# A change to a kernel

A Trainium2 kernel in Tile. Each change is traced through the code before it is run; then its result is given, and at the end why.

## The inputs

From the reference program:

~~~python
kernel_name = 'mk_seq_postln_d1_jaxref_r8_14a54f'
~~~

The reference program's inputs, by name, type and shape:

~~~text
L0_attn_hidden_states: float32 [2, 512, 512]
L0_attn_Wq: float32 [512, 4096]
L0_attn_Wk: float32 [512, 1024]
L0_attn_Wv: float32 [512, 1024]
L0_attn_Wo: float32 [4096, 512]
L0_ffn_W_base: float32 [512, 512]
L0_ffn_b_base: float32 [512]
L0_ffn_W_router: float32 [8, 512]
L0_ffn_b_router: float32 [8]
L0_ffn_lora_A: float32 [8, 512, 16]
L0_ffn_lora_B: float32 [8, 16, 512]
~~~

## The kernel

This version passes the check below.

~~~python
from contextlib import ExitStack, nullcontext
import concourse.bass as bass
import concourse.tile as tile
from concourse import bass_isa, mybir
from concourse.masks import make_identity
from concourse._compat import with_exitstack
F32 = mybir.dt.float32
F32R = mybir.dt.float32r
F16 = mybir.dt.float16
I32 = mybir.dt.int32
BF16 = mybir.dt.bfloat16
AF = mybir.ActivationFunctionType
ALU = mybir.AluOpType
AX = mybir.AxisListType
P = 128
NB, S, HID = 2, 512, 512
NT = S // P
KC = HID // P
NG = 8
HPG = 4
NE, NR = 8, 16
NL = NE * NR + NE
NRAW = 10
NQ = 6
SCALE = float(P) ** -0.5
NEG = -1.0e30
BIG = 3.0e38
EPS = 1e-5
TOP = 14
CUT = 2.0**-24
@with_exitstack
def kernel_body(
    ctx: ExitStack,
    tc: tile.TileContext,
    x: bass.AP,
    xt: bass.AP,
    wq: bass.AP,
    wk: bass.AP,
    wv: bass.AP,
    wo: bass.AP,
    w_base: bass.AP,
    lar_in: bass.AP,
    bias_in: bass.AP,
    lora_b: bass.AP,
    out: bass.AP,
):
    nc = tc.nc
    const = ctx.enter_context(tc.tile_pool(name="const", bufs=1))
    sb = ctx.enter_context(tc.tile_pool(name="sb", bufs=1))
    ps = ctx.enter_context(tc.tile_pool(name="ps", bufs=1, space=bass.MemoryType.PSUM))
    x_rows = x.rearrange("b (t p) d -> (b t) p d", p=P)
    out_rows = out.rearrange("b (t p) d -> (b t) p d", p=P)
    warm = const.tile([P, S], BF16, tag="warm", name="warm")
    nc.vector.memset(warm, 0.0)
    wps = ps.tile([P, S], F32, tag="PV", name="wps", bufs=1)
    for j in range(6):
        nc.tensor.matmul(wps, warm[:, :P], warm, start=True, stop=True)
    ident = const.tile([P, P], F32, tag="ident", name="ident")
    make_identity(nc, ident)
    mask = const.tile([P, S], F32, tag="mask", name="mask")
    nc.gpsimd.memset(mask, 0.0)
    nc.gpsimd.affine_select(
        out=mask[:, S - P : S], in_=mask[:, S - P : S], pattern=[[-1, P]],
        compare_op=ALU.is_ge, fill=NEG, base=0, channel_multiplier=1,
    )
    cmh = const.tile([P, 1], F32, tag="cmh", name="cmh")
    nc.gpsimd.memset(cmh, -0.5)
    acc = {}
    def f(ap):
        return ap.bitcast(F32)
    hist = []
    def sync_load(dst, src):
        with tc.issue_after(hist[-2]) if len(hist) > 1 else nullcontext():
            return nc.sync.dma_start(dst, src)
    def sync_transpose(dst, src):
        hist.append(nc.sync.dma_start_transpose(dst, src).ins)
    def load_raw(src, name):
        raw = sb.tile([P, 512], F32, tag="raw", name=f"raw_{name}", bufs=NRAW)
        sync_load(raw, src if len(src.shape) == 2 else src.rearrange("p a c -> p (a c)"))
        return raw
    def split(hi, lo, view):
        nc.gpsimd.tensor_scalar(hi, view, 1.0, 1.0, ALU.mult, ALU.mult)
        nc.gpsimd.tensor_tensor(lo, view, f(hi), ALU.subtract)
    def split16(hi, lo, view, by, fast=False):
        if fast:
            nc.scalar.activation(hi, view, AF.Copy, scale=by)
        nc.gpsimd.tensor_scalar(view, view, by, 1.0, ALU.mult, ALU.mult)
        if not fast:
            nc.gpsimd.tensor_scalar(hi, view, 1.0, 1.0, ALU.mult, ALU.mult)
        nc.gpsimd.tensor_tensor(lo, view, hi, ALU.subtract)
    def amax(dst, view):
        nc.vector.tensor_reduce(dst, view, AX.X, ALU.max, apply_absolute_value=True)
    def scales(sc, mx, n, name):
        al = sb.tile([P, 8], F32, tag="al", name=f"al{name}", bufs=2)
        nc.gpsimd.partition_all_reduce(al[:, :n], mx, P, bass_isa.ReduceOp.max)
        nc.vector.tensor_scalar(
            sc[:, 1, :n].bitcast(I32), al[:, :n].bitcast(I32), 0x7F800000, None, ALU.bitwise_and
        )
        nc.vector.tensor_scalar(sc[:, 0, :n], sc[:, 1, :n], 2.0**-46, 2.0**-TOP, ALU.max, ALU.mult)
        nc.vector.reciprocal(sc[:, 1, :n], sc[:, 0, :n])
        return sc
    W, SC = {}, {}
    def source(g, j):
        if j < 4:
            return wq[g * HPG + j]
        if j < 6:
            return (wk, wv)[j - 4][g]
        r0 = (g * HPG + j - 6) * P
        return wo[r0 : r0 + P, :]
    def w_tile(g, j):
        shape = [P, 2, KC, P] if j < 6 else [P, 2, HID]
        tag, bufs = ("w", 12) if j < 6 else ("wo", 8)
        W[(g, j)] = sb.tile(shape, F16, tag=tag, name=f"w{g}_{j}", bufs=bufs)
        return [W[(g, j)][:, q].rearrange("p a c -> p (a c)") if j < 6 else W[(g, j)][:, q] for q in range(2)]
    def prepare(g, js):
        raws = [load_raw(source(g, j), f"{g}_{j}") for j in js]
        yield
        name = f"{g}_{js[0]}"
        rows = js[0] >= 6
        mx = sb.tile([P, 8], F32, tag="mx", name=f"mx{name}", bufs=2)
        for k, (j, raw) in enumerate(zip(js, raws)):
            j = k + 1 if rows else j
            amax(mx[:, j : j + 1], raw)
            if k % 2:
                yield
        sc = sb.tile([P, 2, 8], F32, tag="sc", name=f"sc{name}", bufs=8)
        if rows:
            amax(mx[:, 0:1], mx[:, 1:5])
        scales(sc, mx[:, : 1 if rows else 6], 1 if rows else 6, name)
        SC[(g, rows)] = sc
        yield
        for k, (j, raw) in enumerate(zip(js, raws)):
            j = 0 if rows else j
            split16(*w_tile(g, js[k]), raw, sc[:, 1, j : j + 1], g == 0)
            if k % 2:
                yield
    def run(gen):
        for _ in gen:
            pass
    xT, XS, CK = {}, {}, {}
    def load_xT(b, tag, bufs):
        raws = []
        for c in range(KC):
            raw = sb.tile([P, S], F32, tag=tag, name=f"xraw{b}_{c}_{tag}", bufs=bufs)
            if b == 0 and tag == "acc" and c % 2:
                nc.scalar.dma_start(raw, xt[b, :, c, :])
            else:
                sync_load(raw, xt[b, :, c, :])
            raws.append(raw)
        return raws
    def halves(tags, name, shape):
        return [sb.tile(shape, F32R, tag=t, name=f"{name}{q}", bufs=n) for q, (t, n) in enumerate(tags)]
    def split32(hi, lo, view, engine):
        nc.scalar.copy(hi, view)
        engine.tensor_tensor(lo, view, f(hi), ALU.subtract)
    def x_factors(b, sc, col):
        xs = sb.tile([P, 4], F32, tag=f"xs{b}", name=f"xs{b}")
        t = sc[:, 0, col : col + 1]
        nc.vector.tensor_scalar(xs[:, 0:1], t, t, -SCALE * 2.0**48, ALU.mult, ALU.mult)
        nc.vector.tensor_scalar(xs[:, 1:2], t, 2.0**24, None, ALU.mult)
        XS[b] = (xs[:, 0:1], xs[:, 1:2], sc[:, 1, col : col + 1])
        ck = sb.tile([P, 8], F32, tag=f"ck{b}", name=f"ck{b}")
        nc.vector.tensor_scalar(
            ck[:, :6], SC[(0, False)][:, 1, :6], sc[:, 1, col : col + 1], CUT, ALU.mult, ALU.mult
        )
        CK[b] = ck
    def convert_x(b):
        raws = load_xT(b, "raw", NRAW)
        yield
        xT[b] = sb.tile([P, 2, KC, S], F16, tag=f"xT{b}", name=f"xT{b}")
        for c in range(KC):
            split16(xT[b][:, 0, c, :], xT[b][:, 1, c, :], raws[c], XS[b][2], True)
            if c % 2:
                yield
    def load_x(b):
        for t in range(b * NT, b * NT + NT):
            acc[t] = sb.tile([P, HID], F32, tag="acc", name=f"acc{t}", bufs=8)
            sync_load(acc[t], x_rows[t])
    def mm3(dst, pairs, first=True, last=True):
        n = len(pairs)
        for j, (a, b) in enumerate(pairs):
            nc.tensor.matmul(dst, a, b, start=first and j == 0, stop=last and j == n - 1)
    def cut_psum(hi, lo, psrc, by):
        nc.scalar.activation(hi, psrc, AF.Copy, scale=by)
        nc.vector.scalar_tensor_tensor(lo, psrc, by, hi, ALU.mult, ALU.subtract)
    KT, QT, VT, LM = {}, {}, {}, {}
    WR, XR = {}, {}
    def project(dst, g, b, j):
        pairs = []
        for c in range(KC):
            if g:
                w2, x2 = W[(g, j)], xT[b]
                wh, wl, xh, xl = w2[:, 0, c, :], w2[:, 1, c, :], x2[:, 0, c, :], x2[:, 1, c, :]
            else:
                wh, wl, xh, xl = (a[:, c, :] for a in (*WR[j], *XR[b]))
            pairs += [(wh, xh), (wh, xl), (wl, xh)]
        mm3(dst, pairs)
    def cut(b, g, j):
        return CUT if g else CK[b][:, j : j + 1]
    def factors(g, b):
        lm = sb.tile([P, 8], F32, tag="lm", name=f"lm{g}_{b}", bufs=3)
        sc = SC[(g, False)]
        nc.vector.tensor_scalar(lm[:, 4:5], sc[:, 0, 4:5], XS[b][0], None, ALU.mult)
        nc.vector.tensor_scalar(lm[:, 0:4], sc[:, 0, 0:4], lm[:, 4:5], -(2.0**-80), ALU.mult, ALU.min)
        LM[(g, b)] = lm
    def pj(name, tag="pj"):
        return ps.tile([P, S], F32, tag=tag, name=name, bufs={"pj": 2, "S": 4}.get(tag, 1))
    def mul_k(g, b, tag="pj"):
        pk = pj(f"pk{g}_{b}", tag)
        project(pk, g, b, 4)
        return pk
    def end_k(g, b, pk):
        k2 = sb.tile([P, 2, S], F16, tag="K", name=f"k{g}_{b}", bufs=2)
        cut_psum(k2[:, 0, :], k2[:, 1, :], pk, cut(b, g, 4))
        KT[(g, b)] = k2
    def mul_q(g, b, h, tag="pj"):
        pq = pj(f"pq{g}_{b}_{h}", tag)
        project(pq, g, b, h)
        return pq
    def end_q(g, b, h, pq):
        q2 = sb.tile([P, 2, S], F16, tag="Q", name=f"q{g}_{b}_{h}", bufs=NQ)
        cut_psum(q2[:, 0, :], q2[:, 1, :], pq, cut(b, g, h))
        QT[(g, b, h)] = q2
    def mul_v(g, b, tag="pj"):
        pv = pj(f"pvp{g}_{b}", tag)
        project(pv, g, b, 5)
        return pv
    def end_v(g, b, pv):
        v2 = sb.tile([P, 2, S], F16, tag="V2", name=f"v2{g}_{b}")
        cut_psum(v2[:, 0, :], v2[:, 1, :], pv, cut(b, g, 5))
        vt = sb.tile([P, 2 * NT, P], F16, tag="VT", name=f"vt{g}_{b}", bufs=2)
        sync_transpose(vt, v2.rearrange("p a s -> p (a s)"))
        VT[(g, b)] = vt
    def proj(g, b, j):
        if j == 4:
            factors(g, b)
            end_k(g, b, mul_k(g, b))
        elif j == 5:
            end_v(g, b, mul_v(g, b))
        else:
            end_q(g, b, j, mul_q(g, b, j))
    PT = {}
    def unit_a(g, b, i):
        n = P * (i + 1)
        k2, lm = KT[(g, b)], LM[(g, b)]
        phl = sb.tile([P, 2, HPG, n], F16, tag="PHL", name=f"phl{g}_{b}_{i}", bufs=2)
        es = []
        st = sb.tile([P, 4, HPG], F32, tag="ast", name=f"ast{g}_{b}_{i}", bufs=3)
        for h in range(HPG):
            q2 = QT[(g, b, h)]
            sc = ps.tile([P, S], F32, tag="S", name=f"s{g}_{b}_{i}_{h}", bufs=4)
            qs = slice(i * P, (i + 1) * P)
            mm3(sc[:, :n], [
                (q2[:, 0, qs], k2[:, 0, :n]),
                (q2[:, 0, qs], k2[:, 1, :n]),
                (q2[:, 1, qs], k2[:, 0, :n]),
            ])
            nc.vector.tensor_tensor_reduce(
                out=sc[:, :n], in0=sc[:, :n], in1=mask[:, S - n :], scale=lm[:, h : h + 1], scalar=BIG,
                op0=ALU.add, op1=ALU.min, accum_out=st[:, 0, h : h + 1],
            )
            nc.scalar.activation(
                sc[:, :n], sc[:, :n], AF.Exp, bias=st[:, 0, h : h + 1], scale=-1.0, accum_out=st[:, 1, h : h + 1]
            )
            es.append(sc)
            if h % 2 == 0:
                continue
            nc.vector.reciprocal(st[:, 2, h - 1 : h + 1], st[:, 1, h - 1 : h + 1])
            rec = st[:, 2, h - 1 : h + 1]
            nc.vector.scalar_tensor_tensor(st[:, 3, h - 1 : h + 1], rec, 32768.0, rec, ALU.mult, ALU.max)
            for j in (h - 1, h):
                cut_psum(phl[:, 0, j, :], phl[:, 1, j, :], es[j][:, :n], st[:, 3, j : j + 1])
        pt = sb.tile([P, 2, HPG, i + 1, P], F16, tag="PT", name=f"pt{g}_{b}_{i}", bufs=2)
        sync_transpose(
            pt.rearrange("p a h t q -> p (a h t) q"), phl.rearrange("p a h n -> p (a h n)")
        )
        PT[(g, b, i)] = pt
    OT = {}
    def unit_b(g, b, i):
        vt = VT[(g, b)]
        pt = PT.pop((g, b, i))
        pv = ps.tile([P, HPG, P], F32, tag="PV", name=f"pv{g}_{b}_{i}")
        pairs = []
        for kt in range(i + 1):
            vh, vl = vt[:, kt, :], vt[:, NT + kt, :]
            pairs += [(vh, pt[:, 0, :, kt, :]), (vh, pt[:, 1, :, kt, :]), (vl, pt[:, 0, :, kt, :])]
        mm3(pv, pairs)
        o2 = sb.tile([P, 2, HPG, P], F16, tag="O", name=f"o{g}_{b}_{i}", bufs=2)
        cut_psum(o2[:, 0], o2[:, 1], pv, 2.0**-15)
        OT[(g, b, i)] = o2
    def out_factor(g, b):
        lm = LM[(g, b)]
        nc.vector.tensor_scalar(
            lm[:, 7:8], SC[(g, False)][:, 0, 5:6], XS[b][1], SC[(g, True)][:, 0, 0:1], ALU.mult, ALU.mult
        )
    def unit_c(g, b, i, first):
        o2 = OT.pop((g, b, i))
        if first:
            out_factor(g, b)
        pw = ps.tile([P, HID], F32, tag="wo", name=f"pw{g}_{b}_{i}", bufs=1)
        pairs = []
        for h in range(HPG):
            w2 = W[(g, 6 + h)]
            pairs += [(o2[:, 0, h, :], w2[:, 0, :]), (o2[:, 0, h, :], w2[:, 1, :]), (o2[:, 1, h, :], w2[:, 0, :])]
        mm3(pw, pairs)
        a = acc[b * NT + i]
        nc.vector.scalar_tensor_tensor(a, pw, LM[(g, b)][:, 7:8], a, ALU.mult, ALU.add)
    F = {}
    def ffn_setup():
        base = [sb.tile([P, KC, HID], F32R, tag=f"base{q}", name=f"base{q}") for q in range(2)]
        for c in range(KC):
            split(base[0][:, c, :], base[1][:, c, :], load_raw(w_base[:, c, :], f"base{c}"))
            yield
        lar = sb.tile([P, KC, NL], F32, tag="lar", name="lar")
        sync_load(lar, lar_in)
        F["base"], F["lar"] = base, lar
        lb = sb.tile([P, 2, HID], F32R, tag="lorab", name="lorab")
        split(lb[:, 0, :], lb[:, 1, :], load_raw(lora_b, "lorab"))
        F["lb"] = lb
        bias = sb.tile([P, HID + NE], F32, tag="ffnbias", name="ffnbias")
        sync_load(bias, bias_in.broadcast_to([P, HID + NE]))
        F["bias"] = bias
        kk = sb.tile([P, NE], F32, tag="karr", name="karr")
        for e in range(NE):
            nc.gpsimd.memset(kk[:, e : e + 1], float(e + 1))
        F["k"] = kk
    def behind(engine):
        return tc.issue_after(next(i for i in reversed(nc.cur_bb.bb.instructions) if i.engine == engine))
    def layernorm(dst, src, name, tail):
        st = sb.tile([P, 12], F32, tag="lnst", name=f"ln{name}", bufs=2)
        nc.vector.bn_stats(st[:, 0:6], src)
        nc.vector.bn_aggr(st[:, 6:8], st[:, 0:6])
        nc.vector.tensor_scalar(st[:, 9:10], st[:, 7:8], EPS, None, ALU.add)
        with tc.high_priority():
            nc.gpsimd.tensor_tensor(st[:, 8:9], st[:, 9:10], cmh, ALU.pow)
        yield
        with nullcontext() if tail else behind(mybir.EngineType.DVE):
            nc.vector.tensor_scalar(dst, src, st[:, 6:7], st[:, 8:9], ALU.subtract, ALU.mult)
    def ffn(t, tail):
        base, lar, lb, bias, kk = F["base"], F["lar"], F["lb"], F["bias"], F["k"]
        a = acc[t]
        yield from layernorm(a, a, f"a{t}", tail)
        px = ps.tile([P, KC, P], F32, tag="S" if tail else "wo", name=f"px{t}", bufs=4 if tail else 1)
        for c in range(KC):
            nc.tensor.transpose(px[:, c, :], a[:, c * P : (c + 1) * P], ident)
        xf = sb.tile([P, KC, P], F32, tag="xf", name=f"xf{t}")
        x2 = sb.tile([P, 2, KC, P], F32R, tag="x2", name=f"x2{t}")
        nc.scalar.copy(xf, px)
        nc.scalar.copy(x2[:, 0], px)
        nc.vector.tensor_tensor(x2[:, 1], px, f(x2[:, 0]), ALU.subtract)
        nc.gpsimd.tensor_tensor(a, a, bias[:, :HID], ALU.add)
        yield
        pb = ps.tile([P, NL], F32, tag="S" if tail else "pj", name=f"pb{t}", bufs=4 if tail else 2)
        mm3(pb, [(xf[:, c, :], lar[:, c, :]) for c in range(KC)])
        def base_part():
            pa = ps.tile([P, HID], F32, tag="pj", name=f"pa{t}", bufs=2)
            pairs = []
            for c in range(KC):
                xh, xl = x2[:, 0, c, :], x2[:, 1, c, :]
                pairs += [(xh, base[0][:, c, :]), (xh, base[1][:, c, :]), (xl, base[0][:, c, :])]
            mm3(pa, pairs, last=False)
            return pa
        if tail:
            pa = base_part()
        r = sb.tile([P, 6, NE], F32, tag="rt", name=f"rt{t}", bufs=2)
        s = sb.tile([P, 4], F32, tag="rs", name=f"rs{t}", bufs=2)
        z, zs, zc, sup, tmp, w = (r[:, j, :] for j in range(6))
        nc.vector.tensor_tensor(z, pb[:, NE * NR :], bias[:, HID:], ALU.add)
        nc.vector.max(zs, z)
        nc.vector.tensor_tensor_scan(zc, zs, zs, 0.0, ALU.add, ALU.bypass)
        nc.vector.tensor_tensor(tmp, zs, kk, ALU.mult)
        nc.vector.scalar_tensor_tensor(sup, tmp, 1.0, zc, ALU.add, ALU.is_gt, accum_out=s[:, 0:1])
        nc.vector.scalar_tensor_tensor(tmp, kk, s[:, 0:1], zc, ALU.is_equal, ALU.mult, accum_out=s[:, 1:2])
        nc.vector.reciprocal(s[:, 3:4], s[:, 0:1])
        nc.vector.tensor_scalar(s[:, 2:3], s[:, 1:2], -1.0, s[:, 3:4], ALU.add, ALU.mult)
        nc.vector.tensor_scalar(w, z, s[:, 2:3], 0.0, ALU.subtract, ALU.max)
        hw = sb.tile([P, NE, NR], F32, tag="hw", name=f"hw{t}")
        nc.vector.tensor_tensor(
            hw, pb[:, : NE * NR].rearrange("p (e r) -> p e r", e=NE),
            w.unsqueeze(2).broadcast_to([P, NE, NR]), ALU.mult,
        )
        yield
        ph = ps.tile([P, P], F32, tag="S" if tail else "wo", name=f"phw{t}", bufs=4 if tail else 1)
        nc.tensor.transpose(ph, hw.rearrange("p e r -> p (e r)"), ident)
        h2 = sb.tile([P, 2, P], F32R, tag="h2", name=f"h2{t}")
        nc.scalar.copy(h2[:, 0, :], ph)
        nc.vector.tensor_tensor(h2[:, 1, :], ph, f(h2[:, 0, :]), ALU.subtract)
        yield
        if not tail:
            pa = base_part()
        mm3(pa, [(h2[:, 0, :], lb[:, 0, :]), (h2[:, 0, :], lb[:, 1, :]), (h2[:, 1, :], lb[:, 0, :])], first=False)
        nc.vector.tensor_tensor(a, a, pa, ALU.add)
        y = sb.tile([P, HID], F32, tag="y", name=f"y{t}", bufs=2)
        yield from layernorm(y, a, f"b{t}", tail)
        nc.sync.dma_start(out_rows[t], y)
        yield
    live = []
    def step_ffn(one=False):
        for gen in live[:1] if one else live[::-1]:
            if next(gen, "end") == "end":
                live.remove(gen)
    groups = [(g, b) for g in range(NG - 2) for b in range(NB)]
    groups += [(g, b) for b in range(NB) for g in (NG - 2, NG - 1)]
    starts = {g: groups.index((g, 0)) for g in range(NG)}
    units = [(g, b, i if (g, b) != groups[-1] else NT - 1 - i) for g, b in groups for i in range(NT)]
    JS = (4, 0, 1, 5, 2, 3)
    x0 = load_xT(0, "acc", 8)
    w0 = {}
    for j in JS:
        w0[j] = load_raw(source(0, j), f"0_{j}")
    x1 = load_xT(1, "acc", 8)
    XR[0] = halves((("base0", 1), ("base1", 1)), "xr0", [P, KC, S])
    XR[1] = halves((("xr0", 1), ("xr1", 1)), "xr1", [P, KC, S])
    def split_w0(j, engine):
        WR[j] = halves((("w", 12), ("w", 12)), f"wr{j}_", [P, KC, P])
        split32(*(a.rearrange("p a c -> p (a c)") for a in WR[j]), w0[j], engine)
    parked = {}
    split_w0(4, nc.gpsimd)
    for c in range(KC):
        split32(*(a[:, c, :] for a in XR[0]), x0[c], nc.vector)
    parked[4] = mul_k(0, 0, "pj")
    for j, tag, engine in (
        (0, "pj", nc.vector), (1, "PV", nc.gpsimd), (5, "wo", nc.vector), (2, "S", nc.gpsimd), (3, "S", nc.gpsimd)
    ):
        split_w0(j, engine)
        parked[j] = mul_v(0, 0, tag) if j == 5 else mul_q(0, 0, j, tag)
    mx = sb.tile([P, 16], F32, tag="mx0", name="mx0")
    for c in range(KC):
        amax(mx[:, 8 + c : 9 + c], x0[c])
    amax(mx[:, 6:7], mx[:, 8:12])
    for j in JS:
        amax(mx[:, j : j + 1], w0[j])
    sc = sb.tile([P, 2, 8], F32, tag="sc0", name="sc0")
    SC[(0, False)] = scales(sc, mx[:, :7], 7, "0")
    x_factors(0, sc, 6)
    factors(0, 0)
    end_k(0, 0, parked[4])
    end_q(0, 0, 0, parked[0])
    end_q(0, 0, 1, parked[1])
    end_v(0, 0, parked[5])
    end_q(0, 0, 2, parked[2])
    end_q(0, 0, 3, parked[3])
    for c in range(KC):
        split32(*(a[:, c, :] for a in XR[1]), x1[c], nc.vector if c % 2 else nc.gpsimd)
        amax(mx[:, 12 + c : 13 + c], x1[c])
    amax(mx[:, 7:8], mx[:, 12:16])
    sc1 = sb.tile([P, 2, 8], F32, tag="sc1", name="sc1")
    x_factors(1, scales(sc1, mx[:, 7:8], 1, "1"), 0)
    load_x(0)
    run(prepare(0, (6, 7, 8, 9)))
    def step_live():
        step_ffn(s < len(units) - NT + LC)
    jobs = []
    def advance():
        for gen in jobs[:1]:
            if next(gen, "end") == "end":
                jobs.remove(gen)
    LB, LC = 1, 2
    for s in range(len(units) + LC):
        if s < len(units):
            g, b, i = units[s]
            k = s // NT
            nx = groups[k + 1] if k + 1 < len(groups) else None
            if s == 0:
                jobs += [convert_x(0), convert_x(1)]
            if s == NT:
                load_x(1)
            if i == 0 and (g, b) != groups[-1]:
                for g2 in range(1, NG):
                    if starts[g2] == k + 2:
                        jobs.append(prepare(g2, JS))
                    if starts[g2] == k + 1:
                        jobs.append(prepare(g2, (6, 7, 8, 9)))
                if k == 8:
                    jobs.append(ffn_setup())
            advance()
            unit_a(g, b, i)
            step_live()
            if nx:
                for j in ((4, 0), (1,), (5,), (2, 3))[i]:
                    proj(*nx, j)
                    advance()
            step_live()
        if s >= LB and s - LB < len(units):
            unit_b(*units[s - LB])
            step_live()
            advance()
        if s >= LC:
            n = s - LC
            u = units[n]
            unit_c(*u, n % NT == 0)
            advance()
            step_live()
            if u == (NG - 1, 1, NT - 1):
                while live:
                    step_ffn(True)
            if u[0] == NG - 1:
                live.append(ffn(u[1] * NT + u[2], u[1] == NB - 1))
    while live:
        step_ffn()
_OUTS = [((2, 512, 512), "float32")]
def _layout(inputs):
    import numpy as np
    a = {k.split("_", 2)[2]: np.asarray(v) for k, v in inputs.items()}
    def blocks(w):
        return w.reshape(KC, P, -1, P).transpose(2, 1, 0, 3)
    def rows(w):
        return w.reshape(KC, P, -1).transpose(1, 0, 2)
    x = a["hidden_states"]
    lar = np.concatenate([a["lora_A"].transpose(1, 0, 2).reshape(HID, NE * NR), a["W_router"].T], axis=1)
    out = {
        "x": x,
        "xt": x.transpose(0, 2, 1).reshape(NB, KC, P, S).transpose(0, 2, 1, 3),
        "wq": blocks(a["Wq"]),
        "wk": blocks(a["Wk"]),
        "wv": blocks(a["Wv"]),
        "wo": a["Wo"],
        "base": rows(a["W_base"].T),
        "lar": rows(lar),
        "bias": np.concatenate([a["b_base"], a["b_router"]])[None, :],
        "lora_b": a["lora_B"].reshape(NE * NR, HID),
    }
    return {k: np.ascontiguousarray(v) for k, v in out.items()}
def kernel(**inputs):
    import numpy as _np
    import concourse.bacc as _bacc
    import concourse.tile as _tile
    from concourse import mybir as _mybir
    from concourse.bass_utils import run_bass_kernel_spmd as _run
    nc = _bacc.Bacc("TRN2", target_bir_lowering=False, num_devices=1)
    arrays, args = {}, []
    for name, a in _layout(inputs).items():
        arrays[f"in_{name}_dram"] = a
        args.append(nc.dram_tensor(f"in_{name}_dram", a.shape, _mybir.dt.from_np(a.dtype), kind="ExternalInput").ap())
    for i, (shape, dtype) in enumerate(_OUTS):
        dt = _mybir.dt.from_np(_np.dtype(dtype))
        args.append(nc.dram_tensor(f"out_{i}_dram", shape, dt, kind="ExternalOutput").ap())
    with _tile.TileContext(nc) as tc:
        kernel_body(tc, *args)
    r = _run(nc, [arrays], core_ids=[0])
    got = tuple(r.results[0][f"out_{i}_dram"] for i in range(len(_OUTS)))
    return got[0]
~~~

## The check

Each version is built for the chip and then run in the instruction-level simulator with its race detector on. The run must end, and the outputs must be finite and agree with the reference within bounds. A version can fail by a data race, a semaphore race, a deadlock, NaN or inf, wrong values, a read of memory that it has not written, or a refusal by the build. The simulator fills memory that was never written with NaN and refuses most reads of bytes that still belong to an earlier tile. Tile gives a tile its slot at its first write; tiles of one tag take their slots in the order in which the code first writes them, while other ready work may be reordered; a deadlock over slots is found when the kernel is built.

## Change 1, to the kernel above

~~~diff
--- before.py
+++ after.py
@@ -1,7 +1,7 @@
 from contextlib import ExitStack, nullcontext
 import concourse.bass as bass
 import concourse.tile as tile
-from concourse import bass_isa, mybir
+from concourse import mybir
 from concourse.masks import make_identity
 from concourse._compat import with_exitstack
 F32 = mybir.dt.float32
@@ -26,8 +26,8 @@
 NEG = -1.0e30
 BIG = 3.0e38
 EPS = 1e-5
-TOP = 14
-CUT = 2.0**-24
+TOP = 15
+CUT = 2.0**-18
 @with_exitstack
 def kernel_body(
     ctx: ExitStack,
@@ -65,6 +65,8 @@
     )
     cmh = const.tile([P, 1], F32, tag="cmh", name="cmh")
     nc.gpsimd.memset(cmh, -0.5)
+    ones = const.tile([P, P], F32, tag="ones", name="ones")
+    nc.gpsimd.memset(ones, 1.0)
     acc = {}
     def f(ap):
         return ap.bitcast(F32)
@@ -90,13 +92,16 @@
         nc.gpsimd.tensor_tensor(lo, view, hi, ALU.subtract)
     def amax(dst, view):
         nc.vector.tensor_reduce(dst, view, AX.X, ALU.max, apply_absolute_value=True)
-    def scales(sc, mx, n, name):
-        al = sb.tile([P, 8], F32, tag="al", name=f"al{name}", bufs=2)
-        nc.gpsimd.partition_all_reduce(al[:, :n], mx, P, bass_isa.ReduceOp.max)
+    def scales(sc, mx, n, name, tag="pj"):
+        sq = sb.tile([P, 8], F32, tag="sq", name=f"sq{name}", bufs=2)
+        nc.vector.tensor_tensor(sq[:, :n], mx, mx, ALU.mult)
+        tot = ps.tile([P, 8], F32, tag=tag, name=f"tot{name}", bufs=4 if tag == "S" else 2)
+        nc.tensor.matmul(tot[:, :n], ones, sq[:, :n], start=True, stop=True)
         nc.vector.tensor_scalar(
-            sc[:, 1, :n].bitcast(I32), al[:, :n].bitcast(I32), 0x7F800000, None, ALU.bitwise_and
+            sc[:, 1, :n].bitcast(I32), tot[:, :n].bitcast(I32), 24, 23,
+            ALU.logical_shift_right, ALU.logical_shift_left,
         )
-        nc.vector.tensor_scalar(sc[:, 0, :n], sc[:, 1, :n], 2.0**-46, 2.0**-TOP, ALU.max, ALU.mult)
+        nc.vector.tensor_scalar(sc[:, 0, :n], sc[:, 1, :n], 2.0**-109, 2.0 ** (64 - TOP), ALU.max, ALU.mult)
         nc.vector.reciprocal(sc[:, 1, :n], sc[:, 0, :n])
         return sc
     W, SC = {}, {}
@@ -156,8 +161,8 @@
     def x_factors(b, sc, col):
         xs = sb.tile([P, 4], F32, tag=f"xs{b}", name=f"xs{b}")
         t = sc[:, 0, col : col + 1]
-        nc.vector.tensor_scalar(xs[:, 0:1], t, t, -SCALE * 2.0**48, ALU.mult, ALU.mult)
-        nc.vector.tensor_scalar(xs[:, 1:2], t, 2.0**24, None, ALU.mult)
+        nc.vector.tensor_scalar(xs[:, 0:1], t, t, -SCALE / CUT**2, ALU.mult, ALU.mult)
+        nc.vector.tensor_scalar(xs[:, 1:2], t, 1 / CUT, None, ALU.mult)
         XS[b] = (xs[:, 0:1], xs[:, 1:2], sc[:, 1, col : col + 1])
         ck = sb.tile([P, 8], F32, tag=f"ck{b}", name=f"ck{b}")
         nc.vector.tensor_scalar(
@@ -431,7 +436,7 @@
     for j in JS:
         amax(mx[:, j : j + 1], w0[j])
     sc = sb.tile([P, 2, 8], F32, tag="sc0", name="sc0")
-    SC[(0, False)] = scales(sc, mx[:, :7], 7, "0")
+    SC[(0, False)] = scales(sc, mx[:, :7], 7, "0", "S")
     x_factors(0, sc, 6)
     factors(0, 0)
     end_k(0, 0, parked[4])
~~~

### Trace

1. The hunks in order.
- The import drops `bass_isa`.
- `TOP` goes 14 to 15 and `CUT` goes 2^-24 to 2^-18.
- A constant tile `ones` [128,128] F32 is added in pool `const`, 512 bytes per partition.
- `scales` replaces tag `al` with tag `sq` (2 bufs, same size). It adds a PSUM tile `tot` under tag `pj` or `S`, an fp32 matmul, two shifts and new constants.
- `x_factors` writes its constants through `CUT`.
- The first `scales` call passes tag `"S"`.

2. Names. `bass_isa` occurred only in the removed `partition_all_reduce` line. `al` was read only inside `scales`. Nothing dangling remains.

3. Who writes what `scales` reads?
- The first call reads `mx[:, :7]`. Columns 0 to 5 come from the `JS` loop and column 6 from `amax(mx[:, 6:7], mx[:, 8:12])`.
- The second call reads `mx[:, 7:8]`, written just before it.
- `prepare` for the weights fills 0 to 5, because `JS` covers all six. The row form fills 1 to 4, then 0, and passes `mx[:, :1]`.
- `sq[:, :n]` is fully written, the matmul writes `tot[:, :n]`, and only that part is read.
- `ones` is filled by a GpSimd memset over SBUF, and Tile orders it before the matmul.

4. Operand rules.
- The matmul has K=128, M=128 and N at most 7, with both inputs fp32 in SBUF. The kernel already runs fp32 matmuls with `xf` and `lar`. The output is fp32 in PSUM in one bank, with `start=True`, so it inherits no old bits. The zero region is that bank only, and two live tiles never share a bank.
- The shift instruction has one PSUM input, a 4-byte dtype and an SBUF output. The Trainium skill's page on scalar operands says logical shifts are exact on the 32-bit lane and that an immediate is a raw pattern there. The old mask was also an integer immediate. Both ops are of the bit kind, so no arithmetic op is mixed in.

5. PSUM slots. `pj` 2, `S` 4, `PV` 1 and `wo` 1 make 8 banks, and `tot` adds no tag. Could the first call deadlock?
- Parked tiles hold `pj` twice (j = 4, 0), `PV` (1), `wo` (5) and `S` twice (2, 3).
- They are released only by `end_k` and `end_q`, which need `CK`, which needs this `scales`. Under `pj` it would be a cycle.
- The call passes `"S"`, so `tot0` takes the third of four `S` slots. The cycle never forms.

6. The second call uses `pj`. Its slot needs `parked[4]` released by `end_k(0, 0, parked[4])`, earlier in code and fed by `tot0`. It closes. `run(prepare(0, (6, 7, 8, 9)))` follows with `pj` tiles whose only reader is the shift right after.

7. Loop steps. `advance()` sits between complete `proj` calls, each of which makes and cuts its `pj` tile. `ffn` outside the tail finishes with `pb` and `pa` before it yields. In the tail, `pa` stays open across yields. The last `prepare` starts at k = 12 (`starts[7]` is 13), while tail ffns begin in k = 15, so no `tot` competes then. The `issue_after(hist[-2])` edges point backward in code order.

8. Space in bytes per partition.
- const: 1024 + 512 + 2048 + 32 = 3616.
- Large sb tags: raw 20480, w 24576, wo 16384, acc 16384, xT 16384, base 16384, xr 16384, K 4096, Q 12288, V2 2048, VT 4096, PHL 16384, PT 16384, O 4096. Sum 186368.
- FFN: lar 2176, lorab 4096, bias 2080, xf 2048, x2 4096, hw 512, h2 1024, y 4096, rt 384. Running sum 206880.
- Small: sc 512; mx 64, sq 64, lm 96, ast 192, karr 32, lnst 128, rs 64, xs 64, ck 64, mx0 64, sc0 64, sc1 64. Sum 208352.
- With const it is 211968, and `ones` makes 212480.

The skill's SBUF page gives about 208 KiB usable, 212992. That leaves 512 bytes. It fits on this count, though the page's figure is approximate.

9. Does the bit trick give a safe scale? Let tot = 2^e·m with exponent field E = 127 + e. Shift right 24 leaves E>>1 and shift left 23 puts it back in the exponent with a zero mantissa. The value is 2^((E>>1) − 127), and times 2^49 it gives sc0 = 2^((E>>1) − 78).
- e = 0: 127>>1 = 63, sc0 = 2^-15. The peak M < 1.42 scales to at most 46341.
- e = 1: 64, sc0 = 2^-14. M < 2 scales below 32768.
- e = 2: 64. M < 2.83 scales below 46341.

fp16 reaches 65504, and M never exceeds sqrt(tot), so every case stays under 2^15.5. The floor 2^-109 · 2^49 = 2^-60 equals the old 2^-46 · 2^-14.

10. Can tot's rounding matter? Only the exponent is used, and any power of two near it is self-consistent through the reciprocal. All output rows sum the same products, so every partition gets the same scale. sqrt(tot) is at most about 11.3 times M, so the scaled peak stays above about 2^11. The hi/lo pair then keeps roughly 22 bits.

11. Does `CUT` = 2^-18 overflow Q, K or V in fp16? For one token, the squared norm over 512 rows is at most 4·tot, since each partition carries four chunks. The scaled norm is at most 2·2^15.5, for the weight column likewise. The product is at most 4·2^31 = 2^33, and times 2^-18 it is 2^15. No overflow is possible. Typical data with x near unit normal gives e = 10, sc0 = 2^-10, and Q of order 100, so lo keeps useful bits.

12. Group 0 uses unscaled float32r products with `CK` = inverse w scale · inverse x scale · CUT, the same units as `CUT` on scaled products. Consistent.

13. Undoing the factors. The logits carry two cuts, and `xs[:, 0:1]` has −SCALE/CUT² (2^36). V carries one, and `xs[:, 1:2]` has 1/CUT (2^18). No literal 2^24 or 2^48 remains. The clamp −2^-80 is far below typical factors near 2^-15. PV has P rows summing to about 2^15 times V ≤ 2^15, cut by 2^-15, so O is at most about 2^15. wo is scaled by the same `scales`, and `out_factor` multiplies its sc0 back.

14. Neighbours. DVE square, PE matmul and DVE shift cross engines through tracked tiles, and the same-engine chain on `sc` is tracked too. The PSUM bank of `tot` is touched by the PE and then by DVE under a dependency. No race appears.

15. Weighing. The riskiest new access is `tot0` while six parked PSUM tiles are held, and `scales(sc, mx[:, :7], 7, "0", "S")` closes it with a free `S` slot. Overflow is closed by the bounds of steps 9 and 11. The remaining doubt is the 512 bytes of SBUF left and the builder's handling of the shift immediates. The forecast is a pass.

Verdict before the run: it passes the check (chance of passing: 88 in 100).

### Result

The version passed the check.

## Why change 1 passed

A near version deadlocked:

~~~text
DeadlockException: Deadlock detected!
Tile sq0_6_326 (needed by I-327, InstTensorTensor from kernel.py::97) is waiting for a slot of tag 'sq' of pool 'sb' (bufs=2); all of that tag's slots are held by sq0_242, sq1_291.
Tile tot0_244 (needed by I-245, InstMatmult from kernel.py::99) is waiting for a slot of tag 'pj' of pool 'ps' (bufs=2); all of that tag's slots are held by pk0_0_131, pq0_0_0_148.
If the tiles on a line above must be live at the same time, raise bufs= for their tag or give some of them another tag.
  line 543, in kernel: with _tile.TileContext(nc) as tc:
~~~

From that version to this one:

~~~diff
--- before.py
+++ after.py
@@ -93,8 +93,8 @@
     def amax(dst, view):
         nc.vector.tensor_reduce(dst, view, AX.X, ALU.max, apply_absolute_value=True)
-    def scales(sc, mx, n, name):
+    def scales(sc, mx, n, name, tag="pj"):
         sq = sb.tile([P, 8], F32, tag="sq", name=f"sq{name}", bufs=2)
         nc.vector.tensor_tensor(sq[:, :n], mx, mx, ALU.mult)
-        tot = ps.tile([P, 8], F32, tag="pj", name=f"tot{name}", bufs=2)
+        tot = ps.tile([P, 8], F32, tag=tag, name=f"tot{name}", bufs=4 if tag == "S" else 2)
         nc.tensor.matmul(tot[:, :n], ones, sq[:, :n], start=True, stop=True)
         nc.vector.tensor_scalar(
@@ -437,5 +437,5 @@
         amax(mx[:, j : j + 1], w0[j])
     sc = sb.tile([P, 2, 8], F32, tag="sc0", name="sc0")
-    SC[(0, False)] = scales(sc, mx[:, :7], 7, "0")
+    SC[(0, False)] = scales(sc, mx[:, :7], 7, "0", "S")
     x_factors(0, sc, 6)
     factors(0, 0)
~~~

The change could most easily have broken at the PSUM slot of `tot`. The old `scales` used GpSimd and no PSUM. The new one needs a bank while six projections are parked: `pj` holds `parked[4]` and `parked[0]`, `PV` holds `parked[1]`, `wo` holds `parked[5]`, and `S` holds `parked[2]` and `parked[3]`. Each is read by an `end_*` call through `cut`, which needs `CK[0]`. That comes from `x_factors(0, sc, 6)`, so from this `scales` call.

In the near version `tot` always used `pj`. Its message says `tot0_244` waits while `pk0_0_131` and `pq0_0_0_148` hold both slots. Those are `parked[4]` and `parked[0]`, and their release needs `tot0`. The `sq` line is a consequence: `sq0_242` waits for the blocked matmul, `sq1_291` sits behind it, and `sq0_6_326` finds neither of the two slots free.

`scales(sc, mx[:, :7], 7, "0", "S")` with `bufs=4 if tag == "S" else 2` gives `tot0` the third of four `S` slots. Later calls can use `pj`, because `end_k` and `end_q` can then free it. The deciding rule is in the code and the message: a tile waits until its tag has a free slot, and when all of them are held, the release of at least one must not depend on that tile.

On a chip. No chip run of this version is shown, and a pass in the simulator leaves that open.

The trace in hindsight. The forecast was right. Step 5 decided it: it counted the six parked tiles and found the cycle that `pj` would make, before the near version's message was known.

Step 5 has one false detail. "They are released only by `end_k` and `end_q`" omits `parked[5]`, which `end_v(0, 0, parked[5])` releases; that call also needs `CK`, so the conclusion stands.

The SBUF total recounts to 212480 bytes of about 208 KiB, a few hundred left, and the pass shows that it fits the builder. The pass also settles that the build accepts the two shift immediates. The "Q of order 100" of step 11 and the factors "near 2^-15" of step 13 rest on input distributions that are not printed. The bounds of steps 9 and 11 do not need them.

To carry over. When a helper gains a PSUM tile, list at each call which slots of its tag are still held, and check whether the reads that free them need the helper's own result. A tag that is safe at later calls can close a cycle at the first.
